# A change to a kernel

A Trainium2 kernel in Tile for eight cores. Each change is traced through the code before it is run; then its result is given, and at the end why.

## The inputs

From the reference program:

~~~python
kernel_name = 'mk_prb_d1_jaxref_r4_004917'
~~~

The reference program's inputs, by name, type and shape, before any split over the cores:

~~~text
L0_attn_x: bfloat16 [8, 1024, 256]
L0_attn_Wg: bfloat16 [384, 256]
L0_attn_Wi: bfloat16 [384, 256]
L0_attn_conv_w: bfloat16 [384, 1, 4]
L0_attn_conv_b: bfloat16 [384]
L0_attn_lru_Wi: bfloat16 [384, 384]
L0_attn_lru_bi: bfloat16 [384]
L0_attn_lru_Wg: bfloat16 [384, 384]
L0_attn_lru_bg: bfloat16 [384]
L0_attn_lam: bfloat16 [384]
L0_attn_Wo: bfloat16 [256, 384]
L0_ffn_W_r: bfloat16 [256, 256]
L0_ffn_W_k: bfloat16 [256, 256]
L0_ffn_W_v: bfloat16 [256, 256]
L0_ffn_mu_r: bfloat16 [256]
L0_ffn_mu_k: bfloat16 [256]
~~~

## The kernel

This version passes the check below.

~~~python
import concourse.tile as tile
from concourse import mybir
from concourse.masks import make_identity
F32 = mybir.dt.float32
BF = mybir.dt.bfloat16
ACT = mybir.ActivationFunctionType
OP = mybir.AluOpType
P = 128
T = 1024
D = 256
H = 384
CH = 512
NC = T // CH
def input_shard_spec():
    return {"L0_attn_x": (("core_a", "core_b", "hbm"), None, None)}
def kernel(tc, ins, outs):
    nc = tc.nc
    out = outs[0]
    x = ins["L0_attn_x"]
    with tc.tile_pool(name="const", bufs=1) as cp, \
            tc.tile_pool(name="work", bufs=3) as wp, \
            tc.tile_pool(name="psum", bufs=8, space=tile.bass.MemoryType.PSUM) as pp:
        def ps(name="ps"):
            return pp.tile([P, CH], F32, name=name, tag="ps")
        x_sb = cp.tile([P, 8, D], BF, name="x_sb")
        xv = x[0].rearrange("(n p) d -> p n d", p=P)
        nc.sync.dma_start(out=x_sb[:, 0:4, :], in_=xv[:, 0:4, :])
        nc.scalar.dma_start(out=x_sb[:, 4:8, :], in_=xv[:, 4:8, :])
        def load_w(key, no, ni, eng):
            t = cp.tile([P, no // P, ni], BF, name="w_" + key)
            eng.dma_start(out=t[:], in_=ins[key].rearrange("(n p) d -> p n d", p=P))
            return t
        wi_n = load_w("L0_attn_Wi", H, D, nc.sync)
        wg_n = load_w("L0_attn_Wg", H, D, nc.scalar)
        li_n = load_w("L0_attn_lru_Wi", H, H, nc.sync)
        lg_n = load_w("L0_attn_lru_Wg", H, H, nc.sync)
        wk_n = load_w("L0_ffn_W_k", D, D, nc.sync)
        wr_n = load_w("L0_ffn_W_r", D, D, nc.sync)
        wv_n = load_w("L0_ffn_W_v", D, D, nc.sync)
        wo_n = load_w("L0_attn_Wo", D, H, nc.sync)
        vecs = cp.tile([32, P], BF, name="vecs")
        row = {}
        r = 0
        nc.gpsimd.memset(vecs[:], 0.0)
        for key, n in (("L0_attn_conv_b", 3), ("L0_attn_lru_bi", 3), ("L0_attn_lru_bg", 3),
                       ("L0_attn_lam", 3), ("L0_ffn_mu_r", 2), ("L0_ffn_mu_k", 2)):
            nc.gpsimd.dma_start(out=vecs[r:r + n, :], in_=ins[key].rearrange("(n p) -> n p", p=P))
            row[key] = (r, r + n)
            r += n
        cw = cp.tile([P, 3, 4], BF, name="cw")
        nc.gpsimd.dma_start(out=cw[:], in_=ins["L0_attn_conv_w"].rearrange("(n p) o k -> p n (o k)", p=P))
        ident = cp.tile([P, P], BF, name="ident")
        make_identity(nc, ident[:])
        xnT = cp.tile([P, 2, T + 1], BF, name="xnT")
        nc.vector.memset(xnT[:, :, 0:1], 0.0)
        u_sb = cp.tile([P, 3, T + 3], BF, name="u_sb")
        nc.vector.memset(u_sb[:, :, 0:3], 0.0)
        pv = pp.tile([P, 1024], BF, name="pv", tag="ps")
        nc.tensor.transpose(pv[:, 0:32], vecs[:], ident[0:32, 0:32])
        vt = cp.tile([P, 32], F32, name="vt")
        nc.vector.tensor_copy(vt[:], pv[:, 0:32])
        def vec(key):
            a, b = row[key]
            return vt[:, a:b]
        hb = cp.tile([P, 6], F32, name="hb")
        nc.vector.tensor_scalar_mul(hb[:], vt[:, 3:9], 0.5)
        sp = cp.tile([P, 3], F32, name="sp")
        nc.scalar.activation(sp[:], vec("L0_attn_lam"), ACT.Softplus)
        hs = cp.tile([P, 3], F32, name="hs")
        nc.vector.tensor_scalar_mul(hs[:], sp[:], -4.0)
        om = cp.tile([P, 4], F32, name="om")
        nc.vector.tensor_scalar(om[:], vt[:, 12:16], -1.0, 1.0, op0=OP.mult, op1=OP.add)
        eps_t = cp.tile([P, 1], F32, name="eps_t")
        nc.vector.memset(eps_t[:], 1e-5)
        cq_t = cp.tile([P, 1], F32, name="cq_t")
        nc.vector.memset(cq_t[:], 0.25 * (1.0 + 1e-6))
        stats = cp.tile([P, 8, 6], F32, name="stats")
        mv = cp.tile([P, 8, 2], F32, name="mv")
        std = cp.tile([P, 8], F32, name="std")
        rstd = cp.tile([P, 8], F32, name="rstd")
        xn = cp.tile([P, 8, D], BF, name="xn")
        for c in range(2):
            s = slice(4 * c, 4 * c + 4)
            for j in range(4 * c, 4 * c + 4):
                nc.vector.bn_stats(stats[:, j, :], x_sb[:, j, :])
                nc.vector.bn_aggr(mv[:, j, :], stats[:, j, :])
            nc.scalar.activation(std[:, s], mv[:, s, 1], ACT.Sqrt, bias=eps_t[:])
            nc.vector.reciprocal(rstd[:, s], std[:, s])
            for j in range(4 * c, 4 * c + 4):
                nc.vector.tensor_scalar(xn[:, j, :], x_sb[:, j, :], mv[:, j, 0:1], rstd[:, j:j + 1],
                                        op0=OP.subtract, op1=OP.mult)
            pt = pp.tile([P, 2, 4, P], BF, name="pt", tag="ps")
            for k in range(2):
                for j in range(4):
                    nc.tensor.transpose(pt[:, k, j, :], xn[:, 4 * c + j, k * P:(k + 1) * P], ident[:])
            o = xnT[:, :, 1 + c * CH:1 + (c + 1) * CH]
            nc.vector.tensor_copy(o, pt[:].rearrange("p k j t -> p k (j t)"))
        def wtrans(nat, no, ni, name):
            nk = ni // P
            ot = no // P
            res = cp.tile([P, nk, no], BF, name=name)
            k = 0
            while k < nk:
                kk = min(1024 // no, nk - k)
                pt = pp.tile([P, 1024], BF, name="pw", tag="ps")
                for a in range(kk):
                    for b in range(ot):
                        o0 = a * no + b * P
                        nc.tensor.transpose(pt[:, o0:o0 + P], nat[:, b, (k + a) * P:(k + a + 1) * P], ident[:])
                yield_ap = pt[:, 0:kk * no].rearrange("p (a n) -> p a n", a=kk)
                res_ap = res[:, k:k + kk, :]
                k += kk
                yield res, res_ap, yield_ap
        def simple_w(nat, no, ni, name, eng):
            for res, o, i in wtrans(nat, no, ni, name):
                if eng is nc.scalar:
                    nc.scalar.copy(o, i)
                else:
                    eng.tensor_copy(o, i)
            return res
        wiT = simple_w(wi_n, H, D, "wiT", nc.scalar)
        diag = cp.tile([P, 3, 4, P], BF, name="diag")
        cwf = cp.tile([P, 3, 4], F32, name="cwf")
        nc.gpsimd.tensor_copy(cwf[:], cw[:])
        for h in range(3):
            for k in range(4):
                nc.gpsimd.tensor_scalar_mul(diag[:, h, k, :], ident[:], cwf[:, h, k:k + 1])
        wgT = simple_w(wg_n, H, D, "wgT", nc.scalar)
        liT = simple_w(li_n, H, H, "liT", nc.scalar)
        lgT = simple_w(lg_n, H, H, "lgT", nc.vector)
        def mix_w(nat, name, key):
            a0 = row[key][0]
            for res, o, i in wtrans(nat, D, D, name):
                pass
            res2 = cp.tile([P, 2, D], BF, name=name + "p")
            for k in range(2):
                nc.vector.tensor_scalar_mul(res[:, k, :], i[:, k, :], vt[:, a0 + k:a0 + k + 1])
                nc.scalar.activation(res2[:, k, :], i[:, k, :], ACT.Copy, scale=om[:, a0 - 12 + k:a0 - 11 + k])
            return res, res2
        wkT, wkpT = mix_w(wk_n, "wkT", "L0_ffn_mu_k")
        wrT, wrpT = mix_w(wr_n, "wrT", "L0_ffn_mu_r")
        for wvT, o, i in wtrans(wv_n, D, D, "wvT"):
            nc.vector.tensor_scalar_mul(o, i, 0.5)
        woT = simple_w(wo_n, D, H, "woT", nc.scalar)
        gate = cp.tile([P, 3, T], BF, name="gate")
        y_sb = cp.tile([P, 3, T], BF, name="y_sb")
        hh = cp.tile([P, 3, T], BF, name="hh")
        gh = cp.tile([P, 3, T], BF, name="gh")
        mine = cp.tile([P, 8, D], BF, name="mine")
        rvx = cp.tile([P, 8, D], BF, name="rvx")
        def xs(k, c, sh=0):
            return xnT[:, k, 1 + c * CH - sh:1 + (c + 1) * CH - sh]
        def gate_stage(c):
            for h in range(3):
                p = ps()
                for k in range(2):
                    nc.tensor.matmul(p[:], wgT[:, k, h * P:(h + 1) * P], xs(k, c), start=(k == 0), stop=(k == 1))
                nc.scalar.activation(gate[:, h, c * CH:(c + 1) * CH], p[:], ACT.Gelu)
        def u_stage(c):
            for h in range(3):
                p = ps()
                for k in range(2):
                    nc.tensor.matmul(p[:], wiT[:, k, h * P:(h + 1) * P], xs(k, c), start=(k == 0), stop=(k == 1))
                nc.vector.tensor_copy(u_sb[:, h, 3 + c * CH:3 + (c + 1) * CH], p[:])
            for h in range(3):
                p = ps()
                for k in range(4):
                    nc.tensor.matmul(p[:], diag[:, h, k, :], u_sb[:, h, c * CH + k:c * CH + k + CH],
                                     start=(k == 0), stop=(k == 3))
                nc.scalar.activation(y_sb[:, h, c * CH:(c + 1) * CH], p[:], ACT.Identity, bias=vt[:, h:h + 1])
        def lru_stage(c):
            cs = slice(c * CH, (c + 1) * CH)
            for g in range(3):
                pr = ps()
                for k in range(3):
                    nc.tensor.matmul(pr[:], lgT[:, k, g * P:(g + 1) * P], y_sb[:, k, cs], start=(k == 0), stop=(k == 2))
                tr = wp.tile([P, CH], F32, name="tr")
                nc.scalar.activation(tr[:], pr[:], ACT.Tanh, bias=hb[:, 3 + g:4 + g], scale=0.5)
                al = wp.tile([P, CH], F32, name="al")
                nc.scalar.activation(al[:], tr[:], ACT.Exp, bias=hs[:, g:g + 1], scale=hs[:, g:g + 1])
                a2 = wp.tile([P, CH], F32, name="a2")
                nc.gpsimd.tensor_mul(a2[:], al[:], al[:])
                pi = ps()
                for k in range(3):
                    nc.tensor.matmul(pi[:], liT[:, k, g * P:(g + 1) * P], y_sb[:, k, cs], start=(k == 0), stop=(k == 2))
                ti = wp.tile([P, CH], BF, name="ti")
                nc.scalar.activation(ti[:], pi[:], ACT.Tanh, bias=hb[:, g:g + 1], scale=0.5)
                ty = wp.tile([P, CH], BF, name="ty")
                nc.vector.scalar_tensor_tensor(ty[:], ti[:], 1.0, y_sb[:, g, cs], op0=OP.add, op1=OP.mult)
                be = wp.tile([P, CH], BF, name="be")
                nc.scalar.activation(be[:], a2[:], ACT.Sqrt, bias=cq_t[:], scale=-0.25)
                xb = wp.tile([P, CH], BF, name="xb")
                nc.vector.tensor_mul(xb[:], ty[:], be[:])
                init = 0.0 if c == 0 else hh[:, g, c * CH - 1:c * CH]
                nc.vector.tensor_tensor_scan(hh[:, g, cs], al[:], xb[:], init, op0=OP.mult, op1=OP.add)
                nc.gpsimd.tensor_mul(gh[:, g, cs], hh[:, g, cs], gate[:, g, cs])
        def ffn_stage(c):
            ka = wp.tile([P, 2, CH], BF, name="ka")
            for m in range(2):
                p = ps()
                for q in range(4):
                    w = wkT if q < 2 else wkpT
                    nc.tensor.matmul(p[:], w[:, q % 2, m * P:(m + 1) * P], xs(q % 2, c, q // 2),
                                     start=(q == 0), stop=(q == 3))
                rl = wp.tile([P, CH], BF, name="rl")
                nc.scalar.activation(rl[:], p[:], ACT.Relu)
                nc.vector.tensor_mul(ka[:, m, :], rl[:], rl[:])
            for j2 in range(2):
                pr = ps()
                for jj in range(2):
                    t0 = c * CH + (2 * j2 + jj) * P
                    for q in range(4):
                        w = wrT if q < 2 else wrpT
                        sh = q // 2
                        nc.tensor.matmul(pr[:, jj * D:(jj + 1) * D], xnT[:, q % 2, 1 + t0 - sh:1 + t0 - sh + P],
                                         w[:, q % 2, :], start=(q == 0), stop=(q == 3))
                rt = wp.tile([P, 2 * D], BF, name="rt")
                nc.scalar.activation(rt[:], pr[:], ACT.Tanh, scale=0.5)
                pvv = ps()
                for jj in range(2):
                    l0 = (2 * j2 + jj) * P
                    for k in range(2):
                        nc.tensor.matmul(pvv[:, jj * D:(jj + 1) * D], ka[:, k, l0:l0 + P], wvT[:, k, :],
                                         start=(k == 0), stop=(k == 1))
                rv = wp.tile([P, 2 * D], BF, name="rv")
                nc.vector.scalar_tensor_tensor(rv[:], rt[:], 1.0, pvv[:], op0=OP.add, op1=OP.mult)
                jt = c * 4 + 2 * j2
                nc.gpsimd.tensor_add(rvx[:, jt:jt + 2, :].rearrange("p a d -> p (a d)"), rv[:],
                                     x_sb[:, jt:jt + 2, :].rearrange("p a d -> p (a d)"))
        def out_stage(c):
            for j2 in range(2):
                po = ps()
                jt = c * 4 + 2 * j2
                for jj in range(2):
                    t0 = (jt + jj) * P
                    for k in range(3):
                        nc.tensor.matmul(po[:, jj * D:(jj + 1) * D], gh[:, k, t0:t0 + P], woT[:, k, :],
                                         start=(k == 0), stop=(k == 2))
                nc.vector.tensor_add(mine[:, jt:jt + 2, :].rearrange("p a d -> p (a d)"), po[:],
                                     rvx[:, jt:jt + 2, :].rearrange("p a d -> p (a d)"))
        gate_stage(0)
        u_stage(0)
        gate_stage(1)
        u_stage(1)
        lru_stage(0)
        ffn_stage(0)
        lru_stage(1)
        ffn_stage(1)
        out_stage(0)
        out_stage(1)
        every = cp.tile([P, 8, 8, D], BF, name="every")
        ev = every[:].rearrange("p r n d -> p r (n d)")
        with tc.collective(replica_groups=[list(range(8))], shared_outs=[ev], sems=1) as cc:
            (recv,) = cc.sems
            cc.remote_dma_broadcast_einops(ev, mine[:].rearrange("p n d -> p (n d)"), remote_sem=recv,
                                           repeat="R p f -> S p R f")
            cc.wait_inc(recv, 16, acquire=[ev])
        for r in range(8):
            nc.sync.dma_start(out=out[r].rearrange("(n p) d -> p n d", p=P), in_=every[:, r, :, :])
~~~

## The check

Each version is built for the chip and then run in the instruction-level simulator with its race detector on. The run must end, and the outputs must be finite and agree with the reference within bounds. A version can fail by a data race, a semaphore race, a deadlock, NaN or inf, wrong values, a read of memory that it has not written, or a refusal by the build. The simulator fills memory that was never written with NaN and refuses most reads of bytes that still belong to an earlier tile. Tile gives a tile its slot at its first write; tiles of one tag take their slots in the order in which the code first writes them, while other ready work may be reordered; a deadlock over slots is found when the kernel is built.

## Change 1, to the kernel above

~~~diff
--- before.py
+++ after.py
@@ -1,259 +1,326 @@
 import concourse.tile as tile
 from concourse import mybir
+from concourse.libnrt import (
+    PhysicalAddress,
+    get_dma_mask_from_physical,
+    logical_to_physical_core_id,
+)
 from concourse.masks import make_identity
 F32 = mybir.dt.float32
 BF = mybir.dt.bfloat16
 ACT = mybir.ActivationFunctionType
 OP = mybir.AluOpType
+ENG = mybir.EngineType
 P = 128
 T = 1024
 D = 256
 H = 384
 CH = 512
-NC = T // CH
 def input_shard_spec():
     return {"L0_attn_x": (("core_a", "core_b", "hbm"), None, None)}
 def kernel(tc, ins, outs):
     nc = tc.nc
-    out = outs[0]
-    x = ins["L0_attn_x"]
     with tc.tile_pool(name="const", bufs=1) as cp, \
             tc.tile_pool(name="work", bufs=3) as wp, \
             tc.tile_pool(name="psum", bufs=8, space=tile.bass.MemoryType.PSUM) as pp:
-        def ps(name="ps"):
-            return pp.tile([P, CH], F32, name=name, tag="ps")
-        x_sb = cp.tile([P, 8, D], BF, name="x_sb")
-        xv = x[0].rearrange("(n p) d -> p n d", p=P)
-        nc.sync.dma_start(out=x_sb[:, 0:4, :], in_=xv[:, 0:4, :])
-        nc.scalar.dma_start(out=x_sb[:, 4:8, :], in_=xv[:, 4:8, :])
-        def load_w(key, no, ni, eng):
-            t = cp.tile([P, no // P, ni], BF, name="w_" + key)
-            eng.dma_start(out=t[:], in_=ins[key].rearrange("(n p) d -> p n d", p=P))
-            return t
-        wi_n = load_w("L0_attn_Wi", H, D, nc.sync)
-        wg_n = load_w("L0_attn_Wg", H, D, nc.scalar)
-        li_n = load_w("L0_attn_lru_Wi", H, H, nc.sync)
-        lg_n = load_w("L0_attn_lru_Wg", H, H, nc.sync)
-        wk_n = load_w("L0_ffn_W_k", D, D, nc.sync)
-        wr_n = load_w("L0_ffn_W_r", D, D, nc.sync)
-        wv_n = load_w("L0_ffn_W_v", D, D, nc.sync)
-        wo_n = load_w("L0_attn_Wo", D, H, nc.sync)
-        vecs = cp.tile([32, P], BF, name="vecs")
-        row = {}
-        r = 0
-        nc.gpsimd.memset(vecs[:], 0.0)
-        for key, n in (("L0_attn_conv_b", 3), ("L0_attn_lru_bi", 3), ("L0_attn_lru_bg", 3),
-                       ("L0_attn_lam", 3), ("L0_ffn_mu_r", 2), ("L0_ffn_mu_k", 2)):
-            nc.gpsimd.dma_start(out=vecs[r:r + n, :], in_=ins[key].rearrange("(n p) -> n p", p=P))
-            row[key] = (r, r + n)
-            r += n
-        cw = cp.tile([P, 3, 4], BF, name="cw")
-        nc.gpsimd.dma_start(out=cw[:], in_=ins["L0_attn_conv_w"].rearrange("(n p) o k -> p n (o k)", p=P))
-        ident = cp.tile([P, P], BF, name="ident")
-        make_identity(nc, ident[:])
-        xnT = cp.tile([P, 2, T + 1], BF, name="xnT")
-        nc.vector.memset(xnT[:, :, 0:1], 0.0)
-        u_sb = cp.tile([P, 3, T + 3], BF, name="u_sb")
-        nc.vector.memset(u_sb[:, :, 0:3], 0.0)
-        pv = pp.tile([P, 1024], BF, name="pv", tag="ps")
-        nc.tensor.transpose(pv[:, 0:32], vecs[:], ident[0:32, 0:32])
-        vt = cp.tile([P, 32], F32, name="vt")
-        nc.vector.tensor_copy(vt[:], pv[:, 0:32])
-        def vec(key):
-            a, b = row[key]
-            return vt[:, a:b]
-        hb = cp.tile([P, 6], F32, name="hb")
-        nc.vector.tensor_scalar_mul(hb[:], vt[:, 3:9], 0.5)
-        sp = cp.tile([P, 3], F32, name="sp")
-        nc.scalar.activation(sp[:], vec("L0_attn_lam"), ACT.Softplus)
-        hs = cp.tile([P, 3], F32, name="hs")
-        nc.vector.tensor_scalar_mul(hs[:], sp[:], -4.0)
-        om = cp.tile([P, 4], F32, name="om")
-        nc.vector.tensor_scalar(om[:], vt[:, 12:16], -1.0, 1.0, op0=OP.mult, op1=OP.add)
-        eps_t = cp.tile([P, 1], F32, name="eps_t")
-        nc.vector.memset(eps_t[:], 1e-5)
-        cq_t = cp.tile([P, 1], F32, name="cq_t")
-        nc.vector.memset(cq_t[:], 0.25 * (1.0 + 1e-6))
-        stats = cp.tile([P, 8, 6], F32, name="stats")
-        mv = cp.tile([P, 8, 2], F32, name="mv")
-        std = cp.tile([P, 8], F32, name="std")
-        rstd = cp.tile([P, 8], F32, name="rstd")
-        xn = cp.tile([P, 8, D], BF, name="xn")
-        for c in range(2):
-            s = slice(4 * c, 4 * c + 4)
-            for j in range(4 * c, 4 * c + 4):
-                nc.vector.bn_stats(stats[:, j, :], x_sb[:, j, :])
-                nc.vector.bn_aggr(mv[:, j, :], stats[:, j, :])
-            nc.scalar.activation(std[:, s], mv[:, s, 1], ACT.Sqrt, bias=eps_t[:])
-            nc.vector.reciprocal(rstd[:, s], std[:, s])
-            for j in range(4 * c, 4 * c + 4):
-                nc.vector.tensor_scalar(xn[:, j, :], x_sb[:, j, :], mv[:, j, 0:1], rstd[:, j:j + 1],
-                                        op0=OP.subtract, op1=OP.mult)
-            pt = pp.tile([P, 2, 4, P], BF, name="pt", tag="ps")
+        mine = cp.tile([P, 8, D], BF, name="mine")
+        every = cp.tile([P, 8, 8 * D], BF, name="every")
+        with tc.collective(replica_groups=[list(range(8))], shared_outs=[every[:]], sems=3) as cc:
+            with tc.manual_schedule(engines={ENG.PE, ENG.Activation, ENG.DVE, ENG.Pool}):
+                body(tc, nc, ins, outs[0], cp, wp, pp, mine, every, cc)
+def body(tc, nc, ins, out, cp, wp, pp, mine, every, cc):
+    x = ins["L0_attn_x"]
+    def ps(name="ps"):
+        return pp.tile([P, CH], F32, name=name, tag="ps")
+    def psb(name="psb"):
+        return pp.tile([P, 2 * CH], BF, name=name, tag="ps")
+    x_sb = cp.tile([P, 8, D], BF, name="x_sb")
+    xv = x[0].rearrange("(n p) d -> p n d", p=P)
+    lam_c = cp.tile([P, 3], BF, name="lam_c")
+    cw = cp.tile([P, 3, 4], BF, name="cw")
+    vecs = cp.tile([13, P], BF, name="vecs")
+    def load_w(key, no, ni, eng):
+        t = cp.tile([P, no // P, ni], BF, name="w_" + key)
+        eng.dma_start(out=t[:], in_=ins[key].rearrange("(n p) d -> p n d", p=P))
+        return t
+    row = {}
+    r = 0
+    for key, n in (("conv_b", 3), ("lru_bi", 3), ("lru_bg", 3), ("mu_r", 2), ("mu_k", 2)):
+        row[key] = (r, r + n)
+        r += n
+    def load_vec(eng, key, full):
+        a, b = row[key]
+        eng.dma_start(out=vecs[a:b, :], in_=ins[full].rearrange("(n p) -> n p", p=P))
+    nc.sync.dma_start(out=x_sb[:, 0:2, :], in_=xv[:, 0:2, :])
+    nc.scalar.dma_start(out=x_sb[:, 2:4, :], in_=xv[:, 2:4, :])
+    wi_n = load_w("L0_attn_Wi", H, D, nc.sync)
+    nc.scalar.dma_start(out=x_sb[:, 4:8, :], in_=xv[:, 4:8, :])
+    wg_n = load_w("L0_attn_Wg", H, D, nc.sync)
+    lg_n = load_w("L0_attn_lru_Wg", H, H, nc.sync)
+    li_n = load_w("L0_attn_lru_Wi", H, H, nc.sync)
+    wk_n = load_w("L0_ffn_W_k", D, D, nc.sync)
+    wr_n = load_w("L0_ffn_W_r", D, D, nc.sync)
+    wv_n = load_w("L0_ffn_W_v", D, D, nc.sync)
+    wo_n = load_w("L0_attn_Wo", D, H, nc.sync)
+    ident = cp.tile([P, P], BF, name="ident")
+    make_identity(nc, ident[:])
+    nc.gpsimd.dma_start(out=lam_c[:], in_=ins["L0_attn_lam"].rearrange("(n p) -> p n", p=P))
+    nc.gpsimd.dma_start(out=cw[:], in_=ins["L0_attn_conv_w"].rearrange("(n p) o k -> p n (o k)", p=P))
+    load_vec(nc.gpsimd, "conv_b", "L0_attn_conv_b")
+    load_vec(nc.gpsimd, "lru_bi", "L0_attn_lru_bi")
+    load_vec(nc.gpsimd, "lru_bg", "L0_attn_lru_bg")
+    load_vec(nc.gpsimd, "mu_r", "L0_ffn_mu_r")
+    load_vec(nc.gpsimd, "mu_k", "L0_ffn_mu_k")
+    xnT = cp.tile([P, 2, T + 1], BF, name="xnT")
+    nc.vector.memset(xnT[:, :, 0:1], 0.0)
+    u_sb = cp.tile([P, 3, T + 3], BF, name="u_sb")
+    nc.vector.memset(u_sb[:, :, 0:3], 0.0)
+    eps_t = cp.tile([P, 1], F32, name="eps_t")
+    nc.vector.memset(eps_t[:], 1e-5)
+    cq_t = cp.tile([P, 1], F32, name="cq_t")
+    nc.vector.memset(cq_t[:], 0.25 * (1.0 + 1e-6))
+    stats = cp.tile([P, 8, 6], F32, name="stats")
+    mv = cp.tile([P, 8, 2], F32, name="mv")
+    std = cp.tile([P, 8], F32, name="std")
+    rstd = cp.tile([P, 8], F32, name="rstd")
+    xn = cp.tile([P, 8, D], BF, name="xn")
+    def ln_stats(c):
+        s = slice(4 * c, 4 * c + 4)
+        for j in range(4 * c, 4 * c + 4):
+            nc.vector.bn_stats(stats[:, j, :], x_sb[:, j, :])
+        for j in range(4 * c, 4 * c + 4):
+            nc.vector.bn_aggr(mv[:, j, :], stats[:, j, :])
+        nc.scalar.activation(std[:, s], mv[:, s, 1], ACT.Sqrt, bias=eps_t[:])
+        nc.vector.reciprocal(rstd[:, s], std[:, s])
+    def ln_norm(c):
+        for j in range(4 * c, 4 * c + 4):
+            nc.vector.tensor_scalar(xn[:, j, :], x_sb[:, j, :], mv[:, j, 0:1], rstd[:, j:j + 1],
+                                    op0=OP.subtract, op1=OP.mult)
+    def x_trans(c):
+        pt = pp.tile([P, 2, 4, P], BF, name="pt", tag="ps")
+        for k in range(2):
+            for j in range(4):
+                nc.tensor.transpose(pt[:, k, j, :], xn[:, 4 * c + j, k * P:(k + 1) * P], ident[:])
+        o = xnT[:, :, 1 + c * CH:1 + (c + 1) * CH]
+        nc.vector.tensor_copy(o, pt[:].rearrange("p k j t -> p k (j t)"))
+    def w_trans(nat, no, ni, name, evac):
+        nk, ot = ni // P, no // P
+        res = cp.tile([P, nk, no], BF, name=name)
+        k = 0
+        while k < nk:
+            kk = min(1024 // no, nk - k)
+            pt = psb("pw")
+            for a in range(kk):
+                for b in range(ot):
+                    o0 = a * no + b * P
+                    nc.tensor.transpose(pt[:, o0:o0 + P], nat[:, b, (k + a) * P:(k + a + 1) * P], ident[:])
+            evac(res[:, k:k + kk, :], pt[:, 0:kk * no].rearrange("p (a n) -> p a n", a=kk))
+            k += kk
+        return res
+    def ev_act(o, i):
+        nc.scalar.copy(o, i)
+    def ev_dve(o, i):
+        nc.vector.tensor_copy(o, i)
+    gate = cp.tile([P, 3, T], BF, name="gate")
+    y_sb = cp.tile([P, 3, T], BF, name="y_sb")
+    hh = cp.tile([P, 3, T], BF, name="hh")
+    gh = cp.tile([P, 3, T], BF, name="gh")
+    rvx = cp.tile([P, 8, D], BF, name="rvx")
+    ka = cp.tile([P, 2, T], BF, name="ka")
+    rt = cp.tile([P, 8, D], BF, name="rt")
+    def cs_(c):
+        return slice(c * CH, (c + 1) * CH)
+    def xs(k, c, sh=0):
+        return xnT[:, k, 1 + c * CH - sh:1 + (c + 1) * CH - sh]
+    def u_mm(c, h):
+        p = ps("pu")
+        for k in range(2):
+            nc.tensor.matmul(p[:], wiT[:, k, h * P:(h + 1) * P], xs(k, c), start=(k == 0), stop=(k == 1))
+        nc.vector.tensor_copy(u_sb[:, h, 3 + c * CH:3 + (c + 1) * CH], p[:])
+    def gate_mm(c, h):
+        p = ps("pg")
+        for k in range(2):
+            nc.tensor.matmul(p[:], wgT[:, k, h * P:(h + 1) * P], xs(k, c), start=(k == 0), stop=(k == 1))
+        nc.scalar.activation(gate[:, h, cs_(c)], p[:], ACT.Gelu)
+    def conv_mm(c, h):
+        p = ps("pc")
+        for k in range(4):
+            nc.tensor.matmul(p[:], diag[:, h, k, :], u_sb[:, h, c * CH + k:c * CH + k + CH],
+                             start=(k == 0), stop=(k == 3))
+        nc.scalar.activation(y_sb[:, h, cs_(c)], p[:], ACT.Identity, bias=vt[:, h:h + 1])
+    al, a2, be, ty = {}, {}, {}, {}
+    def lru(c, g, sq_eng):
+        pr = ps("pr")
+        for k in range(3):
+            nc.tensor.matmul(pr[:], lgT[:, k, g * P:(g + 1) * P], y_sb[:, k, cs_(c)], start=(k == 0), stop=(k == 2))
+        pi = ps("pi")
+        for k in range(3):
+            nc.tensor.matmul(pi[:], liT[:, k, g * P:(g + 1) * P], y_sb[:, k, cs_(c)], start=(k == 0), stop=(k == 2))
+        tr = wp.tile([P, CH], F32, name="tr", bufs=2)
+        nc.scalar.activation(tr[:], pr[:], ACT.Tanh, bias=hb[:, 3 + g:4 + g], scale=0.5)
+        al[c, g] = wp.tile([P, CH], F32, name="al", bufs=6)
+        nc.scalar.activation(al[c, g][:], tr[:], ACT.Exp, bias=hs[:, g:g + 1], scale=hs[:, g:g + 1])
+        a2[c, g] = wp.tile([P, CH], F32, name="a2", bufs=3)
+        sq_eng.tensor_mul(a2[c, g][:], al[c, g][:], al[c, g][:])
+        ti = wp.tile([P, CH], BF, name="ti", bufs=3)
+        nc.scalar.activation(ti[:], pi[:], ACT.Tanh, bias=hb[:, g:g + 1], scale=0.5)
+        ty[c, g] = wp.tile([P, CH], BF, name="ty", bufs=4)
+        nc.vector.scalar_tensor_tensor(ty[c, g][:], ti[:], 1.0, y_sb[:, g, cs_(c)], op0=OP.add, op1=OP.mult)
+    def beta(c, g):
+        be[c, g] = wp.tile([P, CH], BF, name="be", bufs=4)
+        nc.scalar.activation(be[c, g][:], a2[c, g][:], ACT.Sqrt, bias=cq_t[:], scale=-0.25)
+    def scan(c, g, lo, n, gh_eng):
+        xb = wp.tile([P, n], BF, name="xb", tag="xb", bufs=3)
+        nc.vector.tensor_mul(xb[:], ty[c, g][:, lo:lo + n], be[c, g][:, lo:lo + n])
+        t0 = c * CH + lo
+        init = 0.0 if t0 == 0 else hh[:, g, t0 - 1:t0]
+        nc.vector.tensor_tensor_scan(hh[:, g, t0:t0 + n], al[c, g][:, lo:lo + n], xb[:], init,
+                                     op0=OP.mult, op1=OP.add)
+        gh_eng.tensor_mul(gh[:, g, t0:t0 + n], hh[:, g, t0:t0 + n], gate[:, g, t0:t0 + n])
+    def k_mm(c, m):
+        p = ps("pk")
+        for q in range(4):
+            w = wkT if q < 2 else wkpT
+            nc.tensor.matmul(p[:], w[:, q % 2, m * P:(m + 1) * P], xs(q % 2, c, q // 2),
+                             start=(q == 0), stop=(q == 3))
+        rl = wp.tile([P, CH], BF, name="rl", bufs=2)
+        nc.scalar.activation(rl[:], p[:], ACT.Relu)
+        nc.vector.tensor_mul(ka[:, m, cs_(c)], rl[:], rl[:])
+    def r_mm(jp):
+        pr = ps("prr")
+        for jj in range(2):
+            t0 = (2 * jp + jj) * P
+            for q in range(4):
+                w = wrT if q < 2 else wrpT
+                sh = q // 2
+                nc.tensor.matmul(pr[:, jj * D:(jj + 1) * D], xnT[:, q % 2, 1 + t0 - sh:1 + t0 - sh + P],
+                                 w[:, q % 2, :], start=(q == 0), stop=(q == 3))
+        nc.scalar.activation(rt[:, 2 * jp:2 * jp + 2, :].rearrange("p a d -> p (a d)"), pr[:], ACT.Tanh, scale=0.5)
+    def v_mm(jp, add_eng):
+        pv = ps("pvv")
+        for jj in range(2):
+            t0 = (2 * jp + jj) * P
             for k in range(2):
-                for j in range(4):
-                    nc.tensor.transpose(pt[:, k, j, :], xn[:, 4 * c + j, k * P:(k + 1) * P], ident[:])
-            o = xnT[:, :, 1 + c * CH:1 + (c + 1) * CH]
-            nc.vector.tensor_copy(o, pt[:].rearrange("p k j t -> p k (j t)"))
-        def wtrans(nat, no, ni, name):
-            nk = ni // P
-            ot = no // P
-            res = cp.tile([P, nk, no], BF, name=name)
-            k = 0
-            while k < nk:
-                kk = min(1024 // no, nk - k)
-                pt = pp.tile([P, 1024], BF, name="pw", tag="ps")
-                for a in range(kk):
-                    for b in range(ot):
-                        o0 = a * no + b * P
-                        nc.tensor.transpose(pt[:, o0:o0 + P], nat[:, b, (k + a) * P:(k + a + 1) * P], ident[:])
-                yield_ap = pt[:, 0:kk * no].rearrange("p (a n) -> p a n", a=kk)
-                res_ap = res[:, k:k + kk, :]
-                k += kk
-                yield res, res_ap, yield_ap
-        def simple_w(nat, no, ni, name, eng):
-            for res, o, i in wtrans(nat, no, ni, name):
-                if eng is nc.scalar:
-                    nc.scalar.copy(o, i)
-                else:
-                    eng.tensor_copy(o, i)
-            return res
-        wiT = simple_w(wi_n, H, D, "wiT", nc.scalar)
-        diag = cp.tile([P, 3, 4, P], BF, name="diag")
-        cwf = cp.tile([P, 3, 4], F32, name="cwf")
-        nc.gpsimd.tensor_copy(cwf[:], cw[:])
-        for h in range(3):
-            for k in range(4):
-                nc.gpsimd.tensor_scalar_mul(diag[:, h, k, :], ident[:], cwf[:, h, k:k + 1])
-        wgT = simple_w(wg_n, H, D, "wgT", nc.scalar)
-        liT = simple_w(li_n, H, H, "liT", nc.scalar)
-        lgT = simple_w(lg_n, H, H, "lgT", nc.vector)
-        def mix_w(nat, name, key):
-            a0 = row[key][0]
-            for res, o, i in wtrans(nat, D, D, name):
-                pass
-            res2 = cp.tile([P, 2, D], BF, name=name + "p")
+                nc.tensor.matmul(pv[:, jj * D:(jj + 1) * D], ka[:, k, t0:t0 + P], wvT[:, k, :],
+                                 start=(k == 0), stop=(k == 1))
+        rv = wp.tile([P, 2 * D], BF, name="rv", bufs=2)
+        nc.vector.scalar_tensor_tensor(rv[:], rt[:, 2 * jp:2 * jp + 2, :].rearrange("p a d -> p (a d)"), 1.0, pv[:],
+                                       op0=OP.add, op1=OP.mult)
+        add_eng.tensor_add(rvx[:, 2 * jp:2 * jp + 2, :].rearrange("p a d -> p (a d)"), rv[:],
+                           x_sb[:, 2 * jp:2 * jp + 2, :].rearrange("p a d -> p (a d)"))
+    def o_mm(jp):
+        po = ps("po")
+        for jj in range(2):
+            t0 = (2 * jp + jj) * P
+            for k in range(3):
+                nc.tensor.matmul(po[:, jj * D:(jj + 1) * D], gh[:, k, t0:t0 + P], woT[:, k, :],
+                                 start=(k == 0), stop=(k == 2))
+        nc.vector.tensor_add(mine[:, 2 * jp:2 * jp + 2, :].rearrange("p a d -> p (a d)"), po[:],
+                             rvx[:, 2 * jp:2 * jp + 2, :].rearrange("p a d -> p (a d)"))
+    def send(i, j0, j1):
+        src = mine[:, j0:j1, :].rearrange("p a d -> p (a d)")
+        for arm in tc.SwitchCoreId([ENG.Pool, ENG.SP]):
+            rank = arm.logical % 8
+            root = logical_to_physical_core_id(arm.logical - rank, arm.node_id_4)
+            if rank != 0:
+                pa = PhysicalAddress.from_phys(root, node_id=arm.node_id_4)
+                cc.remote_dma(every[:, rank, j0 * D:j1 * D], src, remote_sem=cc.sems[i], pid=pa.pnc,
+                              routing_id=pa.rid, dma_engine_mask=get_dma_mask_from_physical(arm.pa.phys, root))
+            else:
+                inc = 0
+                for q in range(1, 8):
+                    ph = logical_to_physical_core_id(arm.logical + q, arm.node_id_4)
+                    inc += get_dma_mask_from_physical(ph, root).bit_count()
+                if i == 0:
+                    cc.wait_entry_barrier(synchronizes=[every[:]])
+                cc.wait_inc(cc.sems[i], inc, acquire=[every[:, :, j0 * D:j1 * D]])
+                nc.sync.dma_start(out=out[0].rearrange("(n p) d -> p n d", p=P)[:, j0:j1, :], in_=mine[:, j0:j1, :])
+                for q in range(1, 8):
+                    nc.sync.dma_start(out=out[q].rearrange("(n p) d -> p n d", p=P)[:, j0:j1, :],
+                                      in_=every[:, q, j0 * D:j1 * D].rearrange("p (n d) -> p n d", d=D))
+    lamf = cp.tile([P, 3], F32, name="lamf")
+    sp = cp.tile([P, 3], F32, name="sp")
+    hs = cp.tile([P, 3], F32, name="hs")
+    ln_stats(0)
+    ln_norm(0)
+    wiT = w_trans(wi_n, H, D, "wiT", ev_act)
+    x_trans(0)
+    nc.vector.tensor_copy(lamf[:], lam_c[:])
+    nc.scalar.activation(sp[:], lamf[:], ACT.Softplus)
+    nc.vector.tensor_scalar_mul(hs[:], sp[:], -4.0)
+    diag = cp.tile([P, 3, 4, P], BF, name="diag")
+    cwf = cp.tile([P, 3, 4], F32, name="cwf")
+    nc.gpsimd.tensor_copy(cwf[:], cw[:])
+    for h in range(3):
+        for k in range(4):
+            nc.gpsimd.tensor_scalar_mul(diag[:, h, k, :], ident[:], cwf[:, h, k:k + 1])
+    for h in range(3):
+        u_mm(0, h)
+    pvt = psb("pvt")
+    nc.tensor.transpose(pvt[:, 0:13], vecs[:], ident[0:13, 0:13])
+    vt = cp.tile([P, 13], F32, name="vt")
+    nc.vector.tensor_copy(vt[:], pvt[:, 0:13])
+    hb = cp.tile([P, 6], F32, name="hb")
+    nc.vector.tensor_scalar_mul(hb[:], vt[:, 3:9], 0.5)
+    om = cp.tile([P, 4], F32, name="om")
+    nc.vector.tensor_scalar(om[:], vt[:, 9:13], -1.0, 1.0, op0=OP.mult, op1=OP.add)
+    ln_stats(1)
+    wgT = w_trans(wg_n, H, D, "wgT", ev_act)
+    for h in range(3):
+        gate_mm(0, h)
+    ln_norm(1)
+    lgT = w_trans(lg_n, H, H, "lgT", ev_act)
+    for h in range(3):
+        conv_mm(0, h)
+    x_trans(1)
+    liT = w_trans(li_n, H, H, "liT", ev_dve)
+    for h in range(3):
+        u_mm(1, h)
+    for h in range(3):
+        gate_mm(1, h)
+    for g in range(3):
+        lru(0, g, nc.gpsimd)
+    def mix_w(nat, name, a0):
+        res2 = cp.tile([P, 2, D], BF, name=name + "p")
+        def ev(o, i):
             for k in range(2):
-                nc.vector.tensor_scalar_mul(res[:, k, :], i[:, k, :], vt[:, a0 + k:a0 + k + 1])
-                nc.scalar.activation(res2[:, k, :], i[:, k, :], ACT.Copy, scale=om[:, a0 - 12 + k:a0 - 11 + k])
-            return res, res2
-        wkT, wkpT = mix_w(wk_n, "wkT", "L0_ffn_mu_k")
-        wrT, wrpT = mix_w(wr_n, "wrT", "L0_ffn_mu_r")
-        for wvT, o, i in wtrans(wv_n, D, D, "wvT"):
-            nc.vector.tensor_scalar_mul(o, i, 0.5)
-        woT = simple_w(wo_n, D, H, "woT", nc.scalar)
-        gate = cp.tile([P, 3, T], BF, name="gate")
-        y_sb = cp.tile([P, 3, T], BF, name="y_sb")
-        hh = cp.tile([P, 3, T], BF, name="hh")
-        gh = cp.tile([P, 3, T], BF, name="gh")
-        mine = cp.tile([P, 8, D], BF, name="mine")
-        rvx = cp.tile([P, 8, D], BF, name="rvx")
-        def xs(k, c, sh=0):
-            return xnT[:, k, 1 + c * CH - sh:1 + (c + 1) * CH - sh]
-        def gate_stage(c):
-            for h in range(3):
-                p = ps()
-                for k in range(2):
-                    nc.tensor.matmul(p[:], wgT[:, k, h * P:(h + 1) * P], xs(k, c), start=(k == 0), stop=(k == 1))
-                nc.scalar.activation(gate[:, h, c * CH:(c + 1) * CH], p[:], ACT.Gelu)
-        def u_stage(c):
-            for h in range(3):
-                p = ps()
-                for k in range(2):
-                    nc.tensor.matmul(p[:], wiT[:, k, h * P:(h + 1) * P], xs(k, c), start=(k == 0), stop=(k == 1))
-                nc.vector.tensor_copy(u_sb[:, h, 3 + c * CH:3 + (c + 1) * CH], p[:])
-            for h in range(3):
-                p = ps()
-                for k in range(4):
-                    nc.tensor.matmul(p[:], diag[:, h, k, :], u_sb[:, h, c * CH + k:c * CH + k + CH],
-                                     start=(k == 0), stop=(k == 3))
-                nc.scalar.activation(y_sb[:, h, c * CH:(c + 1) * CH], p[:], ACT.Identity, bias=vt[:, h:h + 1])
-        def lru_stage(c):
-            cs = slice(c * CH, (c + 1) * CH)
-            for g in range(3):
-                pr = ps()
-                for k in range(3):
-                    nc.tensor.matmul(pr[:], lgT[:, k, g * P:(g + 1) * P], y_sb[:, k, cs], start=(k == 0), stop=(k == 2))
-                tr = wp.tile([P, CH], F32, name="tr")
-                nc.scalar.activation(tr[:], pr[:], ACT.Tanh, bias=hb[:, 3 + g:4 + g], scale=0.5)
-                al = wp.tile([P, CH], F32, name="al")
-                nc.scalar.activation(al[:], tr[:], ACT.Exp, bias=hs[:, g:g + 1], scale=hs[:, g:g + 1])
-                a2 = wp.tile([P, CH], F32, name="a2")
-                nc.gpsimd.tensor_mul(a2[:], al[:], al[:])
-                pi = ps()
-                for k in range(3):
-                    nc.tensor.matmul(pi[:], liT[:, k, g * P:(g + 1) * P], y_sb[:, k, cs], start=(k == 0), stop=(k == 2))
-                ti = wp.tile([P, CH], BF, name="ti")
-                nc.scalar.activation(ti[:], pi[:], ACT.Tanh, bias=hb[:, g:g + 1], scale=0.5)
-                ty = wp.tile([P, CH], BF, name="ty")
-                nc.vector.scalar_tensor_tensor(ty[:], ti[:], 1.0, y_sb[:, g, cs], op0=OP.add, op1=OP.mult)
-                be = wp.tile([P, CH], BF, name="be")
-                nc.scalar.activation(be[:], a2[:], ACT.Sqrt, bias=cq_t[:], scale=-0.25)
-                xb = wp.tile([P, CH], BF, name="xb")
-                nc.vector.tensor_mul(xb[:], ty[:], be[:])
-                init = 0.0 if c == 0 else hh[:, g, c * CH - 1:c * CH]
-                nc.vector.tensor_tensor_scan(hh[:, g, cs], al[:], xb[:], init, op0=OP.mult, op1=OP.add)
-                nc.gpsimd.tensor_mul(gh[:, g, cs], hh[:, g, cs], gate[:, g, cs])
-        def ffn_stage(c):
-            ka = wp.tile([P, 2, CH], BF, name="ka")
-            for m in range(2):
-                p = ps()
-                for q in range(4):
-                    w = wkT if q < 2 else wkpT
-                    nc.tensor.matmul(p[:], w[:, q % 2, m * P:(m + 1) * P], xs(q % 2, c, q // 2),
-                                     start=(q == 0), stop=(q == 3))
-                rl = wp.tile([P, CH], BF, name="rl")
-                nc.scalar.activation(rl[:], p[:], ACT.Relu)
-                nc.vector.tensor_mul(ka[:, m, :], rl[:], rl[:])
-            for j2 in range(2):
-                pr = ps()
-                for jj in range(2):
-                    t0 = c * CH + (2 * j2 + jj) * P
-                    for q in range(4):
-                        w = wrT if q < 2 else wrpT
-                        sh = q // 2
-                        nc.tensor.matmul(pr[:, jj * D:(jj + 1) * D], xnT[:, q % 2, 1 + t0 - sh:1 + t0 - sh + P],
-                                         w[:, q % 2, :], start=(q == 0), stop=(q == 3))
-                rt = wp.tile([P, 2 * D], BF, name="rt")
-                nc.scalar.activation(rt[:], pr[:], ACT.Tanh, scale=0.5)
-                pvv = ps()
-                for jj in range(2):
-                    l0 = (2 * j2 + jj) * P
-                    for k in range(2):
-                        nc.tensor.matmul(pvv[:, jj * D:(jj + 1) * D], ka[:, k, l0:l0 + P], wvT[:, k, :],
-                                         start=(k == 0), stop=(k == 1))
-                rv = wp.tile([P, 2 * D], BF, name="rv")
-                nc.vector.scalar_tensor_tensor(rv[:], rt[:], 1.0, pvv[:], op0=OP.add, op1=OP.mult)
-                jt = c * 4 + 2 * j2
-                nc.gpsimd.tensor_add(rvx[:, jt:jt + 2, :].rearrange("p a d -> p (a d)"), rv[:],
-                                     x_sb[:, jt:jt + 2, :].rearrange("p a d -> p (a d)"))
-        def out_stage(c):
-            for j2 in range(2):
-                po = ps()
-                jt = c * 4 + 2 * j2
-                for jj in range(2):
-                    t0 = (jt + jj) * P
-                    for k in range(3):
-                        nc.tensor.matmul(po[:, jj * D:(jj + 1) * D], gh[:, k, t0:t0 + P], woT[:, k, :],
-                                         start=(k == 0), stop=(k == 2))
-                nc.vector.tensor_add(mine[:, jt:jt + 2, :].rearrange("p a d -> p (a d)"), po[:],
-                                     rvx[:, jt:jt + 2, :].rearrange("p a d -> p (a d)"))
-        gate_stage(0)
-        u_stage(0)
-        gate_stage(1)
-        u_stage(1)
-        lru_stage(0)
-        ffn_stage(0)
-        lru_stage(1)
-        ffn_stage(1)
-        out_stage(0)
-        out_stage(1)
-        every = cp.tile([P, 8, 8, D], BF, name="every")
-        ev = every[:].rearrange("p r n d -> p r (n d)")
-        with tc.collective(replica_groups=[list(range(8))], shared_outs=[ev], sems=1) as cc:
-            (recv,) = cc.sems
-            cc.remote_dma_broadcast_einops(ev, mine[:].rearrange("p n d -> p (n d)"), remote_sem=recv,
-                                           repeat="R p f -> S p R f")
-            cc.wait_inc(recv, 16, acquire=[ev])
-        for r in range(8):
-            nc.sync.dma_start(out=out[r].rearrange("(n p) d -> p n d", p=P), in_=every[:, r, :, :])
+                nc.vector.tensor_scalar_mul(o[:, k, :], i[:, k, :], vt[:, 9 + a0 + k:10 + a0 + k])
+                nc.vector.tensor_scalar_mul(res2[:, k, :], i[:, k, :], om[:, a0 + k:a0 + k + 1])
+        return w_trans(nat, D, D, name, ev), res2
+    wkT, wkpT = mix_w(wk_n, "wkT", 2)
+    for h in range(3):
+        conv_mm(1, h)
+    for g in range(3):
+        beta(0, g)
+    for m in range(2):
+        k_mm(0, m)
+    for g in range(3):
+        scan(0, g, 0, CH, nc.gpsimd)
+    for g in range(3):
+        lru(1, g, nc.vector if g == 2 else nc.gpsimd)
+    wrT, wrpT = mix_w(wr_n, "wrT", 0)
+    wvT = w_trans(wv_n, D, D, "wvT", lambda o, i: nc.vector.tensor_scalar_mul(o, i, 0.5))
+    for m in range(2):
+        k_mm(1, m)
+    woT = w_trans(wo_n, D, H, "woT", ev_dve)
+    for jp in range(2):
+        r_mm(jp)
+    for jp in range(2):
+        v_mm(jp, nc.gpsimd)
+    for jp in range(2, 4):
+        r_mm(jp)
+    for g in range(3):
+        beta(1, g)
+    for jp in range(2):
+        o_mm(jp)
+    for g in range(3):
+        scan(1, g, 0, CH // 2, nc.vector)
+    for jp in range(2, 4):
+        v_mm(jp, nc.gpsimd)
+    send(0, 0, 4)
+    o_mm(2)
+    send(1, 4, 6)
+    for g in range(3):
+        scan(1, g, CH // 2, CH // 2, nc.vector)
+    o_mm(3)
+    send(2, 6, 8)
~~~

### Trace

1. The hunks in order.
- Imports: adds `PhysicalAddress`, `get_dma_mask_from_physical`, `logical_to_physical_core_id` and `ENG`; `NC` goes.
- `kernel`: `mine` and `every` `[P, 8, 8 * D]` are allocated first. The body runs inside a collective with `sems=3`, under `manual_schedule` for PE, Activation, DVE and Pool.
- Loads: `vecs` shrinks to 13 rows without a memset, `lam_c` has its own DMA, and x comes in three pieces.
- Helpers: weight transposes, LN, u, gate, conv, LRU, FFN and output become per-tile functions. Tags `al`, `a2`, `ty`, `be`, `xb`, `tr`, `ti`, `rl`, `rv` get explicit `bufs`; `ka` and `rt` become full-length constants.
- `send`: gather to rank 0 in three pieces replaces the broadcast; only rank 0 writes `out`.
- Tail: a new hand-written order, with the second scan halved.

2. Does any byte of `vecs` stay unwritten now that the memset is gone? Rows are conv_b 0:3, lru_bi 3:6, lru_bg 6:9, mu_r 9:11, mu_k 11:13. Five `load_vec` calls fill 0 to 12, and the transpose reads `vecs[:]` with `ident[0:13, 0:13]`. All 13 rows are written. The output is an odd run of 13 bf16 elements; the Trainium skill (PSUM) says a 2-byte PE transpose works in pairs and an odd count zeroes the half-word after the last element. That half-word is column 13, and `pvt[:, 0:13]` is all that is read. Values are right; whether the builder accepts an odd run is not printed, which leaves a small risk.

3. Indices of the vectors. `hb` takes `vt[:, 3:9]`: columns 0..2 are bi and 3..5 are bg, matching `hb[:, g:g + 1]` and `hb[:, 3 + g:4 + g]`. `om` comes from `vt[:, 9:13]`. `mix_w(wk_n, "wkT", 2)` reads `vt` 11, 12 and `om` 2, 3, which are mu_k; `mix_w(wr_n, "wrT", 0)` reads 9, 10 and 0, 1, which are mu_r. The lambda load `"(n p) -> p n"` puts element 128n+p at [p, n], the layout the old transpose gave. It is a 2-byte strided DMA, slow but legal as far as the skill says.

4. Weight transposes. For no=384, ni=256: kk=min(2,2)=2, 768 columns. For H by H: kk=2, then kk=1 at k=2. For `woT`: no=256, nk=3, kk=3, 768 columns. For D by D: kk=2, one trip, so `ev` in `mix_w` writes `res2[:, 0:2]` completely. Every tile is at most 1024 bf16, which is 2 KiB, one bank.

5. Names read before they exist? `u_mm(0, h)` follows `wiT`; `gate_mm` follows `wgT`; `conv_mm(0, h)` follows `diag` and `vt`; `lru(0, ...)` follows `lgT`, `liT`, `hb`, `hs`; `k_mm(0)` follows `wkT, wkpT`; `r_mm` follows `wrT`; `v_mm` follows `wvT`; `o_mm` follows `woT`. The closures find each name bound.

6. Data reads. `conv_mm(0, h)` reads `u_sb` columns 0..514: the memset wrote 0..2 and `u_mm(0)` 3..514. `conv_mm(1, h)` reads 512..1026, after `u_mm(1)` wrote 515..1026. `k_mm(0)` with sh=1 starts at `xnT` column 0, which is memset. `r_mm(3)` ends at column 1024, written by `x_trans(1)`. `v_mm(2)` reads `ka` at 512, written by `k_mm(1, m)` earlier.

7. The scan. `scan(0, g, 0, 512)` starts at 0.0. `scan(1, g, 0, 256)` starts from `hh[:, g, 511:512]`; the last, lo=256, has t0=768 and starts from column 767. Both columns are written by earlier scans of the same g. `o_mm(2)` reads `gh` 512..767, written by the first half; `o_mm(3)` reads 768..1023, after the second half. The arithmetic is that of the unsplit scan.

8. Do the fixed engine orders deadlock on slots? `al` has 6 slots for 6 tiles. `a2` has 3: `lru(1, 0)` is the fourth write, and `beta(0, g)`, its release, stands earlier. `ty` has 4: the fifth write, `lru(1, 1)`, needs ty(0,0), released by `scan(0, 0)` before. `be` has 4: the fifth, be(1,1), needs be(0,0), read by that same scan. `xb`, `tr`, `ti`, `rl`, `rv` are consumed inside the function that writes them. For each tag the release precedes the reuse in code order, so no cycle forms.

9. PSUM. Every `ps` tile but `pvt` is written and evacuated inside one helper, `pvt` is transposed into and copied out by adjacent lines of the body, and `lru` holds two of eight at once. In `r_mm`, `v_mm` and `o_mm` two groups share a bank, and the second `start` comes only after the first group ended. The Trainium skill (PSUM) says `first_mm` clears bits, not data, so the finished first half survives. Evacuation waits are Tile's. No GpSimd operand is in PSUM: the tiles that `nc.gpsimd` handles, such as `a2`, `gh`, `rvx` and `diag`, are all SBUF.

10. `send`. Pieces 0:4, 4:6, 6:8 of `mine` come after `o_mm(0..1)`, `o_mm(2)`, `o_mm(3)`. Rank r writes root's `every[:, r, j0 * D:j1 * D]`, disjoint across ranks and pieces. Each piece has its own semaphore, so no increment of one piece meets another's wait. Sender mask: `get_dma_mask_from_physical(arm.pa.phys, root)`; receiver: the sum over q=1..7 of `.bit_count()` for `(ph, root)`, where `ph` is logical root+q. The same function and pair occur on both sides, so the total waited for is the total of all seven senders. The old constant 16 served eight equal contributions; here the count is derived, so no constant has to agree.

11. Could the root overtake data? `cc.wait_inc(..., acquire=[every[:, :, j0 * D:j1 * D]])` precedes the seven reads, q=1..7. Slot 0 is never written, but `out[0]` is taken from `mine`. Layout: column (n, d) within the row matches `mine`'s n d flattening. Good.

12. Could the blocked Pool of the root stall its own work? After `send(0, 0, 4)`, the remaining scans use `nc.vector`, `o_mm` uses PE and DVE, and the last `v_mm(…, nc.gpsimd)` stands before the first send. Senders wait for their own `mine` and, presumably, for entry. So no Pool work sits behind a wait that needs it.

13. The entry barrier: the root, which sends nothing, calls `wait_entry_barrier` when i is 0; senders call nothing explicit. Whether `cc.remote_dma` waits for the root's ready signal inside each arm is not printed. `every` is never written locally, so no local write could be overtaken in any case.

14. Ranks 1..7 no longer write `out`. The old code wrote all of it on every core. Whether the check reads each core's copy is not shown; if it did, unwritten output would give NaN. The deliberate root gather fits a check that reads rank 0, but the lines do not settle it.

15. Weighing: slots, indices, scan split and semaphore totals close. The riskiest new access is the root's read of `every[:, q, j0 * D:j1 * D]`, closed by the `wait_inc` on `cc.sems[i]` with the summed mask counts. Open matters are the sole writer of `out`, the sender side of the entry barrier and the 13-column transpose; none is shown to fail. The forecast is a pass.

Verdict before the run: it passes the check (chance of passing: 70 in 100).

### Result

The version passed the check.

## Why change 1 passed

A near version produced NaN or inf:

~~~text
concourse.bass_interp.WorkerFailure: Worker process crashed during simulation: 1 (exit code 1), 2 (exit code 1), 3 (exit code 1), 4 (exit code 1), 5 (exit code 1), 6 (exit code 1), 7 (exit code 1), 8 (exit code 1)
Worker 1 raised bass_rust.NonfiniteError: pvt_231 has 384 nan elements, 18.75%
(The other workers' errors are in this exception's `raised`, and on stderr.)
~~~

From that version to this one:

~~~diff
--- before.py
+++ after.py
@@ -39,5 +39,5 @@
     lam_c = cp.tile([P, 3], BF, name="lam_c")
     cw = cp.tile([P, 3, 4], BF, name="cw")
-    vecs = cp.tile([16, P], BF, name="vecs")
+    vecs = cp.tile([13, P], BF, name="vecs")
     def load_w(key, no, ni, eng):
         t = cp.tile([P, no // P, ni], BF, name="w_" + key)
@@ -258,7 +258,7 @@
         u_mm(0, h)
     pvt = psb("pvt")
-    nc.tensor.transpose(pvt[:, 0:16], vecs[:], ident[0:16, 0:16])
-    vt = cp.tile([P, 16], F32, name="vt")
-    nc.vector.tensor_copy(vt[:], pvt[:, 0:16])
+    nc.tensor.transpose(pvt[:, 0:13], vecs[:], ident[0:13, 0:13])
+    vt = cp.tile([P, 13], F32, name="vt")
+    nc.vector.tensor_copy(vt[:], pvt[:, 0:13])
     hb = cp.tile([P, 6], F32, name="hb")
     nc.vector.tensor_scalar_mul(hb[:], vt[:, 3:9], 0.5)
~~~

The riskiest spot is `vecs`. The passing kernel before the change held `vecs` as `[32, P]`, and `nc.gpsimd.memset(vecs[:], 0.0)` covered rows that no load wrote. The change removes that memset and only DMAs write `vecs` now, so every row whose column the copy out of `pvt` reads must come from one. The five `load_vec` calls fill 3+3+3+2+2 = 13 rows, and `vecs = cp.tile([13, P], BF, name="vecs")` with `ident[0:13, 0:13]` and `pvt[:, 0:13]` reads exactly those.

The near version kept 16 rows and read all of them with `vecs[:]`, leaving rows 13 to 15 unwritten. The message fits: `pvt_231 has 384 nan elements, 18.75%` is 3 columns times 128 partitions, out of 16 times 128 = 2048. The columns after 12 are copied into `vt` but used by nothing after that; the check stops at the tile itself. The deciding rule comes from the check's text and the message: memory never written holds NaN, and NaN that a PE transpose carries on from it fails once the transposed tile is read there.

The gather holds too: each piece has its own semaphore, and `acquire=[every[:, :, j0 * D:j1 * D]]` makes the root's later DMAs out of those slices wait for the summed mask counts.

The trace in hindsight. The forecast was right. Step 2 decided it: it recounts 13 rows, five loads and a 13-column read. Step 12 overstates its premise, "the blocked Pool of the root", as far as `cc.wait_inc` goes: it executes nothing here and holds no engine; the root's later accesses of the acquired `every` slices wait. Its conclusion stands. Step 7 is too strong in its last sentence: the second half starts from `hh[:, g, 767:768]`, which is stored in bf16, so the carried state can be rounded there where an unsplit scan need not round it; the pass shows that the bounds allow it. Steps 13 and 14 rested on unprinted behaviour of the sender's entry and of the check. The pass settles that build and simulator accept the 13-column transpose, that the handshake runs, and that the check accepts rank 0 as sole writer of `out`. How a chip treats the odd run was not run; the Trainium skill's PSUM page describes it.

To carry over. When a change drops the memset of a staging tile, count the rows its DMAs write and check that the tile and every read of it, padding rows included, span no more than those.
